# A change to a kernel

A Trainium2 kernel in raw Bass. Each change is traced through the code before it is run; then its result is given, and at the end why.

## The inputs

From the reference program:

~~~python
kernel_name = 'mk_xattn_seq_d2_seqx_r8_81db83'
~~~

The reference program's inputs, by name, type and shape:

~~~text
x: float32 [64, 64, 256]
ctx_2048: float32 [64, 64, 256]
mask_1x1xSxS2_fc1: float32 [1, 1, 64, 64]
mask_Bx1xSxS2_ff1: float32 [64, 1, 64, 64]
L0_xattn_ln1_s: float32 [256]
L0_xattn_ln1_b: float32 [256]
L0_xattn_w_qkv: float32 [256, 768]
L0_xattn_b_qkv: float32 [768]
L0_xattn_w_ao: float32 [256, 256]
L0_xattn_b_ao: float32 [256]
L0_xattn_ln2_s: float32 [256]
L0_xattn_ln2_b: float32 [256]
L0_xattn_w_q: float32 [256, 256]
L0_xattn_b_q: float32 [256]
L0_xattn_w_kv: float32 [256, 512]
L0_xattn_b_kv: float32 [512]
L0_xattn_w_co: float32 [256, 256]
L0_xattn_b_co: float32 [256]
L0_xattn_ln3_s: float32 [256]
L0_xattn_ln3_b: float32 [256]
L0_xattn_w1: float32 [256, 1024]
L0_xattn_b1: float32 [1024]
L0_xattn_w2: float32 [1024, 256]
L0_xattn_b2: float32 [256]
L1_xattn_ln1_w: float32 [256]
L1_xattn_ln1_b: float32 [256]
L1_xattn_ln2_w: float32 [256]
L1_xattn_ln2_b: float32 [256]
L1_xattn_maa_x: float32 [256]
L1_xattn_maa_w1: float32 [256, 160]
L1_xattn_maa_w2: float32 [5, 32, 256]
L1_xattn_maa_stack: float32 [1, 5, 256]
L1_xattn_time_decay: float32 [256]
L1_xattn_td_w1: float32 [256, 64]
L1_xattn_td_w2: float32 [64, 256]
L1_xattn_u: float32 [32, 8, 1]
L1_xattn_Wr: float32 [256, 256]
L1_xattn_Wk: float32 [256, 256]
L1_xattn_Wv: float32 [256, 256]
L1_xattn_Wg: float32 [256, 256]
L1_xattn_Wo: float32 [256, 256]
L1_xattn_gn_w: float32 [256]
L1_xattn_gn_b: float32 [256]
L1_xattn_ffn_maa_k: float32 [256]
L1_xattn_ffn_maa_r: float32 [256]
L1_xattn_Wfk: float32 [256, 256]
L1_xattn_Wfr: float32 [256, 256]
L1_xattn_Wfv: float32 [256, 256]
~~~

## The kernel

This version passes the check below. Parts that the changes do not touch are left out, as marked.

~~~python
import concourse.bass as bass
from concourse import mybir
from contextlib import ExitStack
import numpy as np
FP32 = mybir.dt.float32
ALU = mybir.AluOpType
ACT = mybir.ActivationFunctionType
AX = mybir.AxisListType
B, S, C = 64, 64, 256
P = 128
HALVES = C // P
TILES = B * S // P
BPT = P // S
NH, HD = 16, 16
PAIRS = NH // 2
POOL_GROUPS, ACT_GROUPS = (0, 1), (2, 3)
PW = 2 * HD + 2
F1 = 4 * C
EPS = 1e-5
MASKED = 10000.0
RH, RS = 32, 8
HPH = RH // HALVES
DM, DD, NMIX = 32, 64, 5
COLS = {}
for _name, _n in (("ln1_s", 2), ("ln1_b", 2), ("b_q_self", 2), ("b_k_self", 2), ("b_v_self", 2),
                  ("ln2_s", 2), ("ln2_b", 2), ("b_q_cross", 2), ("b_k_cross", 2), ("b_v_cross", 2),
                  ("ln3_s", 2), ("ln3_b", 2), ("b1", 8), ("r_ln1_w", 2), ("r_ln1_b", 2),
                  ("r_ln2_w", 2), ("r_ln2_b", 2), ("maa_x", 2), ("maa_stack", 2 * NMIX),
                  ("time_decay", 2), ("u", 2), ("gn_w", 2), ("gn_b", 2), ("ffn_maa_k", 2),
                  ("ffn_maa_r", 2)):
    COLS[_name] = (sum(n for _, n in COLS.values()), _n)
NCOLS = sum(n for _, n in COLS.values())
def ds(t, n):
    return bass.ds(t * n, n)
def later(n):
    return not isinstance(n, int) or n > 0
class Core:
    pass
def semaphores(nc, ctx, *names):
    return [ctx.enter_context(nc.semaphore(n)) for n in names]
def col(core, name, i):
# ... lines 42 to 63 stand in the diff
            nc.gpsimd.memset(core.eps[:, :], EPS).then_inc(prepared, 1)
            nc.gpsimd.memset(core.k_heads[:, :, :, :], 0.0).then_inc(prepared, 1)
            pool.wait_ge(prepared, 3)
            for e in range(2):
                for b in range(BPT):
# ... lines 69 to 113 stand in the diff
        block = ctx.enter_context(nc.Block())
# ... lines 115 to 120 stand in the diff
            nc.vector.tensor_tensor(b, mean_even, mean_odd, ALU.subtract)
            nc.vector.tensor_tensor(core.neg_mean[:, :], mean_even, mean_odd, ALU.add).then_inc(step, 1)
            dve.wait_ge(step, 1)
            nc.vector.tensor_tensor(b, b, b, ALU.mult).then_inc(step, 1)
            dve.wait_ge(step, 2)
            nc.vector.tensor_scalar(b, b, 0.25, None, ALU.mult).then_inc(step, 1)
            dve.wait_ge(step, 3)
            nc.vector.scalar_tensor_tensor(out=c, in0=a, scalar=1.0 / C, in1=b, op0=ALU.mult,
                                           op1=ALU.add).then_inc(var_ready, 1)
            dve.wait_ge(std_ready, 1)
            nc.vector.reciprocal(core.rstd[:, :], a).then_inc(step, 1)
            dve.wait_ge(step, 4)
            nc.vector.scalar_tensor_tensor(out=core.neg_mean[:, :], in0=core.neg_mean[:, :], scalar=-0.5,
                                           in1=core.rstd[:, :], op0=ALU.mult, op1=ALU.mult)
        @block.scalar
        def _(act):
            act.wait_ge(var_ready, 1)
            nc.scalar.activation(a, c, ACT.Sqrt, bias=core.eps[:, :]).then_inc(std_ready, 1)
def attention_phase(core, cross):
    nc = core.nc
    kind = "cross" if cross else "self"
    n = int(cross)
    ln_s, ln_b = ("ln2_s", "ln2_b") if cross else ("ln1_s", "ln1_b")
    wq, q0 = (core.w["w_q"], 0) if cross else (core.w["w_qkv"], 0)
    wk, k0 = (core.w["w_kv"], 0) if cross else (core.w["w_qkv"], C)
    wv, v0 = (core.w["w_kv"], C) if cross else (core.w["w_qkv"], 2 * C)
    wo = core.w["w_co"] if cross else core.w["w_ao"]
    with ExitStack() as ctx:
        def sb(name, shape):
            return ctx.enter_context(nc.sbuf_tensor(f"{kind}_{name}", shape, FP32))
# ... lines 151 to 156 left out
        probs = sb("probs", [P, NH * S])
        zT = sb("zT", [P, PAIRS, P])
        row_max = sb("row_max", [P, NH])
        recip = sb("recip", [P, NH])
        heads = sb("heads", [P, C])
        headsT = sb("headsT", [P, HALVES, P])
        encT = sb("encT", [P, HALVES, P]) if cross else None
        kvT = encT if cross else lnT
        tr, qk, vv, proj = (core.banks[i] for i in (0, 1, 2, 7))
        tr, trh = tr[:, 0:C], tr[:, C:2 * C]
        scores = core.psum[:, 3 * 512:5 * 512].rearrange("p (h k) -> p h k", k=S)
        outs = core.psum[:, 3 * 512:5 * 512].rearrange("p (r n) -> p r n", n=P)
        pT = core.psum[:, 5 * 512:7 * 512]
# ... lines 170 to 175 stand in the diff
         k_spread_act) = semaphores(nc, ctx, *(f"{kind}_{s}" for s in names))
        block = ctx.enter_context(nc.Block())
        def there(t):
            return not isinstance(t, int) or t < TILES
        if cross:
            @block.sync
            def _(sp):
                def load(t):
                    sp.dma_start(encT[:, :, :], core.dram["enc"][:, :, ds(t, P)]).then_inc(enc_loaded, 16)
                load(0)
                with sp.Fori(1, TILES) as t:
                    sp.wait_ge(v_ready, t)
                    load(t)
        def spread_keys(eng, groups):
            for g in groups:
                rows = slice(32 * g, 32 * (g + 1))
                last = eng.tensor_tensor(
                    k_heads[rows, :, 2 * g:2 * g + 2, :],
                    kT[rows, :, :].unsqueeze(2).to_broadcast([32, HALVES * BPT, 2, S]),
                    core.parity[rows, :].unsqueeze(1).unsqueeze(3).to_broadcast([32, HALVES * BPT, 2, S]), ALU.mult)
            return last
        @block.gpsimd
        def _(pool):
            def add_bias(t):
                pool.wait_ge(xn_ready, t + 1)
                if later(t):
                    pool.wait_ge(k_spread_pool, t)
                xt = core.x[:, ds(t, C)]
                nc.gpsimd.tensor_tensor(xt, xt, core.rows[:, n, :], ALU.add).then_inc(bias_added, 1)
            def spread(t):
                pool.wait_ge(bias_added, t + 1)
                pool.wait_ge(k_copied, t + 1)
                spread_keys(nc.gpsimd, POOL_GROUPS).then_inc(k_spread_pool, 1)
            add_bias(0)
            spread(0)
            with pool.Fori(1, TILES) as t:
                add_bias(t)
                spread(t)
        @block.tensor
        def _(pe):
            def transpose_in(t):
# ... lines 217 to 221 left out
                for half in range(HALVES):
                    last = nc.tensor.transpose(tr[:, half * P:(half + 1) * P], xn[:, half * P:(half + 1) * P],
                                               core.ident[:, :])
                last.then_inc(xnT_ready, 1)
            def project_qk(t):
                pe.wait_ge(ln_ready, t + 1)
                if cross:
                    pe.wait_ge(enc_loaded, 16 * t + 16)
                for dst, w, c0, src in ((0, wq, q0, lnT), (HALVES, wk, k0, kvT)):
# ... lines 231 to 322 left out
        def _(act):
            def normalise(t):
                if later(t):
                    act.wait_ge(xnT_ready, t)
                nc.scalar.activation(xn[:, :], core.x[:, ds(t, C)], ACT.Identity, scale=core.rstd[:, ds(t, 1)],
                                     bias=core.neg_mean[:, ds(t, 1)]).then_inc(xn_ready, 1)
# ... lines 329 to 338 left out
            def copy_qk(t):
# ... lines 340 to 343 left out
                for half in range(HALVES):
                    last = nc.scalar.activation(
                        kT[:, half * BPT:(half + 1) * BPT, :].rearrange("p b k -> p (b k)"),
                        qk[:, (HALVES + half) * P:(HALVES + half + 1) * P], ACT.Identity,
                        bias=col(core, f"b_k_{kind}", half))
# ... lines 349 to 353 left out
            def spread(t, g):
                act.wait_ge(k_copied, t + 1)
                rows = slice(32 * g, 32 * (g + 1))
                for e in range(2):
                    last = nc.scalar.activation(k_heads[rows, :, 2 * g + e, :], kT[rows, :, :], ACT.Copy,
                                                scale=core.parity[rows, e:e + 1])
                last.then_inc(k_spread_act, 1)
            def copy_values(t):
# ... lines 362 to 364 left out
                for e in range(2):
                    for b in range(BPT):
                        a = b * PW + e * HD
                        last = nc.scalar.activation(
                            core.vpad[e * S:(e + 1) * S, :, a:a + HD],
# ... lines 370 to 386 left out
            def copy_heads(t):
# ... lines 388 to 390 left out
                for half in range(HALVES):
                    last = nc.scalar.activation(headsT[:, half, :], trh[:, half * P:(half + 1) * P], ACT.Identity,
                                                bias=col(core, f"b_v_{kind}", half))
                last.then_inc(headsT_copied, 1)
            def body(t):
# ... lines 396 to 399 left out
                    copy_heads(t - 1)
                if there(t + 2):
                    copy_qk(t + 2)
                    spread(t + 2, ACT_GROUPS[0])
                if there(t + 1):
                    copy_values(t + 1)
                if there(t + 2):
                    spread(t + 2, ACT_GROUPS[1])
                if there(t + 1):
                    exps(t + 1)
                if there(t + 3):
                    normalise(t + 3)
# ... lines 412 to 417 stand in the diff
            copy_values(0)
            copy_ln(1)
            normalise(2)
            copy_qk(1)
            for g in ACT_GROUPS:
                spread(1, g)
            exps(0)
            body(0)
            with act.Fori(1, TILES - 3) as t:
                body(t)
            for t in range(TILES - 3, TILES):
                body(t)
            copy_heads(TILES - 1)
        @block.vector
        def _(dve):
            def apply_mask(t):
                mask = core.cross_mask[:, ds(t, S)] if cross else core.self_mask[:, :]
# ... lines 435 to 437 left out
                nc.vector.tensor_tensor(z[:, :, :], scores, mask.unsqueeze(1).to_broadcast([P, NH, S]),
                                        ALU.mult).then_inc(masked, 1)
            def subtract_max(t):
                bias = core.cross_bias[:, ds(t, S)] if cross else core.self_bias[:, :]
                dve.wait_ge(masked, t + 1)
                nc.vector.tensor_tensor(z[:, :, :], z[:, :, :], bias.unsqueeze(1).to_broadcast([P, NH, S]),
                                        ALU.add).then_inc(biased, 1)
# ... lines 445 to 449 left out
            def divide(t):
                dve.wait_ge(out_ready, t + 1)
                for b in range(BPT):
                    rows = slice(b * S, (b + 1) * S)
                    last = nc.vector.reciprocal(recip[rows, :].rearrange("p (r e) -> p r e", e=2),
                                                outs[rows, :, b * PW + 2 * HD:(b + 1) * PW])
# ... lines 456 to 459 left out
                for b in range(BPT):
                    rows = slice(b * S, (b + 1) * S)
                    last = nc.vector.tensor_tensor(
                        heads[rows, :].rearrange("p (r e d) -> p r e d", e=2, d=HD),
                        outs[rows, :, b * PW:b * PW + 2 * HD].rearrange("p r (e d) -> p r e d", e=2),
                        recip[rows, :].rearrange("p (r e) -> p r e", e=2).unsqueeze(3).to_broadcast([S, PAIRS, 2, HD]),
                        ALU.mult)
                last.then_inc(heads_ready, 1)
            def add_residual(t):
                xt = core.x[:, ds(t, C)]
                dve.wait_ge(proj_ready, t + 1)
                dve.wait_ge(bias_added, t + 1)
                nc.vector.tensor_tensor(xt, proj[:, 0:C], xt, ALU.add).then_inc(x_ready, 1)
                dve.wait_ge(x_ready, t + 1)
                nc.vector.bn_stats(core.stats[:, ds(t, 6)], xt)
            def body(t):
                if there(t + 1):
                    apply_mask(t + 1)
                    subtract_max(t + 1)
# ... lines 479 to 484 stand in the diff
            with dve.Fori(1, TILES - 1) as t:
                body(t)
            body(TILES - 1)
            add_residual(TILES - 1)
def gelu_phase(core):
    nc = core.nc
    n4 = 4
    runs, hidden = TILES // n4, F1 // P
    w1, w2 = core.w["w1"], core.w["w2"]
    with ExitStack() as ctx:
        def sb(name, shape):
            return ctx.enter_context(nc.sbuf_tensor(f"gelu_{name}", shape, FP32))
# ... lines 497 to 503 left out
        (xn_ready, xnT_ready, ln_ready, up_ready, gelu_ready, down_ready, x_ready,
         bias_added) = semaphores(nc, ctx, *(f"gelu_{s}" for s in names))
        block = ctx.enter_context(nc.Block())
        @block.gpsimd
        def _(pool):
            with pool.Fori(0, runs) as s:
                pool.wait_ge(xn_ready, s + 1)
                xs = core.x[:, ds(s, n4 * C)].rearrange("p (j c) -> p j c", j=n4)
                nc.gpsimd.tensor_tensor(xs, xs, core.rows[:, 2, :].unsqueeze(1).to_broadcast([P, n4, C]),
                                        ALU.add).then_inc(bias_added, 1)
        @block.tensor
        def _(pe):
            def transpose(s):
# ... lines 517 to 519 left out
                for half in range(HALVES):
                    for j in range(n4):
                        last = nc.tensor.transpose(tr[half][:, j * P:(j + 1) * P],
                                                   xn[:, j, half * P:(half + 1) * P], core.ident[:, :])
                last.then_inc(xnT_ready, 1)
            def up(s):
                pe.wait_ge(ln_ready, s + 1)
                for h in range(hidden):
                    if h >= len(up_banks) or later(s):
                        pe.wait_ge(gelu_ready, s * hidden + h + 1 - len(up_banks))
                    for kb in range(HALVES):
                        last = nc.tensor.matmul(up_banks[h % len(up_banks)], w1[:, kb, h * P:(h + 1) * P],
                                                lnT[:, kb, :], start=(kb == 0), stop=(kb == HALVES - 1))
                    last.then_inc(up_ready, 1)
            def down(s):
# ... lines 535 to 537 left out
                for j in range(n4):
                    for h in range(hidden):
                        last = nc.tensor.matmul(down_banks[j // 2][:, (j % 2) * C:(j % 2 + 1) * C],
                                                hT[:, h, j * P:(j + 1) * P], w2[:, h, :],
# ... lines 542 to 555 left out
        def _(act):
            def copy_in(s):
                act.wait_ge(xnT_ready, s + 1)
                for half in range(HALVES):
                    last = nc.scalar.activation(lnT[:, half, :], tr[half], ACT.Identity,
                                                scale=col(core, "ln3_s", half), bias=col(core, "ln3_b", half))
                last.then_inc(ln_ready, 1)
            def gelus(s):
                if later(s):
                    act.wait_ge(down_ready, 2 * s)
                for h in range(hidden):
                    act.wait_ge(up_ready, s * hidden + h + 1)
                    nc.scalar.activation(hT[:, h, :], up_banks[h % len(up_banks)], ACT.Gelu_apprx_tanh,
                                         bias=col(core, "b1", h)).then_inc(gelu_ready, 1)
            copy_in(0)
            gelus(0)
            copy_in(1)
            with act.Fori(1, runs - 1) as s:
                gelus(s)
                copy_in(s + 1)
            gelus(runs - 1)
        @block.vector
        def _(dve):
            def normalise(s):
                if later(s):
                    dve.wait_ge(xnT_ready, s)
                for j in range(n4):
                    t = s * n4 + j
                    last = nc.vector.tensor_scalar(xn[:, j, :], core.x[:, ds(t, C)], core.rstd[:, ds(t, 1)],
                                                   core.neg_mean[:, ds(t, 1)], ALU.mult, ALU.add)
                last.then_inc(xn_ready, 1)
            def add_residual(s):
                for j in range(n4):
                    t = s * n4 + j
                    if j % 2 == 0:
                        dve.wait_ge(down_ready, 2 * s + j // 2 + 1)
                    if j == 0:
                        dve.wait_ge(bias_added, s + 1)
                    xt = core.x[:, ds(t, C)]
                    nc.vector.tensor_tensor(xt, down_banks[j // 2][:, (j % 2) * C:(j % 2 + 1) * C], xt,
                                            ALU.add).then_inc(x_ready, 1)
                for j in range(n4):
                    t = s * n4 + j
                    dve.wait_ge(x_ready, t + 1)
                    nc.vector.bn_stats(core.stats[:, ds(t, 6)], core.x[:, ds(t, C)])
            normalise(0)
            normalise(1)
            add_residual(0)
            with dve.Fori(1, runs - 1) as s:
                normalise(s + 1)
                add_residual(s)
            add_residual(runs - 1)
MIX = (1, 0, 3, 2, 4)
NW, NK, NR, NV, NG = range(NMIX)
# ... lines 610 to 617 left out
def group(n):
    q, part = divmod(n, JQ // JG)
    return q % HALVES, q // HALVES * JQ + part * JG
def recurrence_phase(core):
    nc = core.nc
    w = core.w
    with ExitStack() as ctx:
        def sb(name, shape):
            return ctx.enter_context(nc.sbuf_tensor(f"rec_{name}", shape, FP32))
# ... lines 627 to 654 left out
        sem = dict(zip(names, semaphores(nc, ctx, *(f"rec_{n}" for n in names))))
# ... lines 656 to 659 left out
        block = ctx.enter_context(nc.Block())
# ... lines 661 to 669 left out
        def _(pool):
            def step_back(s):
                pool.wait_ge(xa_ready, s + 1)
                if later(s):
                    pool.wait_ge(mixed_ready, s * NMIX)
                nc.gpsimd.tensor_tensor(sx[:, :, :, :].rearrange("p h b t -> p (h b) t"),
                                        xa[:, :, :, 0:S].rearrange("p h b t -> p (h b) t"),
                                        xa[:, :, :, 1:S + 1].rearrange("p h b t -> p (h b) t"),
                                        ALU.subtract).then_inc(sx_ready, 1)
            def make_bonus(s, u):
                pool.wait_ge(copied, s * 3 + 2)
                if later(s):
                    pool.wait_ge(bonus_sum_ready, s)
                nc.gpsimd.tensor_tensor(bonus[:, :, :], rT[:, u, :, :],
                                        kT[:, u, :, :, :].rearrange("p h b t -> p h (b t)"),
                                        ALU.mult).then_inc(bonus_ready, 1)
            def mixes(s):
                for m in range(NMIX):
                    pool.wait_ge(mixed_ready, s * NMIX + m + 1)
                    if m >= 2:
                        pool.wait_ge(proj_ready, s * NMIX + m - 1)
                    nc.gpsimd.tensor_tensor(
                        xm[:, m % 2, :, :].rearrange("p h (b t) -> p (h b) t", t=S),
                        mixed[:, m % 2, :, :].rearrange("p h (b t) -> p (h b) t", t=S),
                        xa[:, :, :, 1:S + 1].rearrange("p h b t -> p (h b) t"), ALU.add).then_inc(xm_ready, 1)
            def body(s, u, more, _):
                if more:
                    step_back(s + 1)
                make_bonus(s, u)
                if more:
                    mixes(s + 1)
            step_back(0)
            mixes(0)
            bodies(pool, body)
        @block.tensor
        def _(pe):
# ... lines 706 to 725 left out
            def mix(s, m):
# ... lines 727 to 731 left out
                rows = slice(f * DM, (f + 1) * DM) if f < 4 else slice(0, DM)
                w2, x = (core.maa_w2a, mixer_a) if f < 4 else (core.maa_w2b, mixer_b)
# ... lines 734 to 787 left out
            def spread(s, u, n):
# ... lines 789 to 798 left out
            def sum_heads(s, q):
# ... lines 800 to 803 left out
                for jl in range(JQ):
                    rows = slice(jl * RH, (jl + 1) * RH)
# ... lines 806 to 847 left out
        def _(act):
# ... lines 849 to 856 left out
            def copy_in(s):
# ... lines 858 to 860 left out
                for half in range(HALVES):
                    last = nc.scalar.activation(xa[:, half, :, 1:S + 1],
                                                tr[:, half * RT:(half + 1) * RT].rearrange("p (b t) -> p b t", t=S),
                                                ACT.Identity, scale=col(core, "r_ln1_w", half),
                                                bias=col(core, "r_ln1_b", half))
                last = nc.scalar.activation(xa[:, :, :, 0], core.state_rows[:, 1, :, ds(s, RB)], ACT.Copy)
                last.then_inc(xa_ready, 1)
            def mixer(s):
                act.wait_ge(mixer_ready, s + 1)
                nc.scalar.activation(mixer_a[:, :], small[:, 0:RT], ACT.Tanh)
                nc.scalar.activation(mixer_b[:, :], small[0:DM, RT:2 * RT], ACT.Tanh).then_inc(mixer_tanh, 1)
            def copy(s, u, m):
                act.wait_ge(proj_ready, s * NMIX + m + 1)
                bank = proj_banks[m % 2]
                if m == NW:
                    nc.scalar.activation(decay_in[:, :], tr[0:DD, 0:RT], ACT.Tanh).then_inc(decay_tanh, 1)
# ... lines 877 to 881 left out
                else:
                    dst = rT if m == NR else vT
                    nc.scalar.activation(dst[:, u, :, :].rearrange("p h t -> p (h t)"), bank, ACT.Copy).then_inc(copied, 1)
            def decay(s, u):
                act.wait_ge(decay_ready, s + 1)
                for half in range(HALVES):
                    last = nc.scalar.activation(decay_exp[:, half * RB:(half + 1) * RB, :].rearrange("p b t -> p (b t)"),
                                                tr[:, half * RT:(half + 1) * RT], ACT.Exp,
                                                bias=col(core, "time_decay", half))
# ... lines 891 to 893 left out
            def square(s):
# ... lines 895 to 897 left out
                nc.scalar.activation(o_sq[:, :], core.o[:, ds(s, CH * C)], ACT.Square).then_inc(sq_ready, 1)
# ... lines 899 to 928 left out
        def _(dve):
# ... lines 930 to 948 left out
            def gate(s):
                dve.wait_ge(gate_ready, s + 1)
                nc.vector.scalar_tensor_tensor(out=core.gate[:, ds(s, HALVES * RT)], in0=gate_tanh[:, :], scalar=1.0,
                                               in1=proj_banks[NG % 2], op0=ALU.add, op1=ALU.mult).then_inc(gate_done, 1)
            def recur(s, u, n):
# ... lines 954 to 962 left out
                nc.vector.tensor_tensor(
                    st[:, n, :, :, 1:S], v_bank.rearrange("p (j b t) -> p j b t", j=JG, t=S)[:, :, :, 0:S - 1],
                    kT[:, u, half, :, 0:S - 1].unsqueeze(1).to_broadcast([P, JG, RB, S - 1]),
                    ALU.mult).then_inc(kv_ready, 1)
# ... lines 967 to 974 left out
                nc.vector.tensor_tensor(states, states, rT[:, u, half, :].unsqueeze(1).to_broadcast([P, JG, RT]),
                                        ALU.mult).then_inc(read_ready, 1)
            def add_bonus(s, u):
                dve.wait_ge(bonus_sum_ready, s + 1)
                nc.vector.tensor_tensor(bonus_v[:, :, :], vT[:, u, :, :],
                                        tr[:, 0:RT].unsqueeze(1).to_broadcast([P, HALVES, RT]),
                                        ALU.mult).then_inc(o_bonus, 1)
            def add_up(s):
# ... lines 983 to 986 left out
                nc.vector.tensor_tensor(o[:, :], o_bank, bonus_v[:, :, :].rearrange("p h t -> p (h t)"),
                                        ALU.add).then_inc(o_ready, 1)
            def centre(s):
                dve.wait_ge(oT_ready, s + 1)
                nc.vector.tensor_reduce(out=mean[:, :].rearrange("p (c h) -> p c h", c=CH),
                                        in_=small.rearrange("p (c j h) -> p c h j", c=CH, j=RS),
                                        op=ALU.add, axis=AX.X).then_inc(mean_ready, 1)
# ... lines 994 to 1000 left out
            def sum_squares(s):
                dve.wait_ge(sq_ready, s + 1)
                nc.vector.tensor_reduce(out=core.var[:, ds(s, CH * RH)].rearrange("p (c h) -> p c h", c=CH),
                                        in_=o_sq[:, :].rearrange("p (c j h) -> p c h j", c=CH, j=RS),
                                        op=ALU.add, axis=AX.X).then_inc(var_stored, 1)
# ... lines 1006 to 1045 left out
def gate_phase(core):
    nc = core.nc
    with ExitStack() as ctx:
        def sb(name, shape):
            return ctx.enter_context(nc.sbuf_tensor(f"gate_{name}", shape, FP32))
        rstd = sb("rstd", [P, TILES * RH])
        on = sb("on", [P, 2, CH * C])
# ... lines 1053 to 1055 left out
        (std_ready, rstd_ready, on_ready, onT_ready, onT_copied, y_ready, proj_ready, x_ready) = semaphores(
            nc, ctx, *(f"gate_{s}" for s in ("std_ready", "rstd_ready", "on_ready", "onT_ready", "onT_copied",
                                             "y_ready", "proj_ready", "x_ready")))
        block = ctx.enter_context(nc.Block())
        @block.tensor
        def _(pe):
            def transpose(s, u):
                pe.wait_ge(on_ready, s + 1)
                if later(s - 1):
                    pe.wait_ge(onT_copied, s - 1)
                for half in range(HALVES):
                    for c in range(CH):
                        a = half * RT + c * P
                        last = nc.tensor.transpose(tr[u][:, a:a + P], on[:, u, c * C + half * P:c * C + (half + 1) * P],
                                                   core.ident[:, :])
                last.then_inc(onT_ready, 1)
            def project(s, u):
                pe.wait_ge(y_ready, s + 1)
                if later(s - 1):
                    pe.wait_ge(x_ready, s - 1)
                for c in range(CH):
                    for kb in range(HALVES):
                        a = kb * RT + c * P
                        last = nc.tensor.matmul(proj[u][:, c * C:(c + 1) * C], yT[:, u, a:a + P], core.w["WoT"][:, kb, :],
                                                start=(kb == 0), stop=(kb == HALVES - 1))
                last.then_inc(proj_ready, 1)
            def body(s, u):
                if run_there(s + 2):
                    transpose(s + 2, u)
                project(s, u)
            transpose(0, 0)
            transpose(1, 1)
            run_pairs(pe, body)
        @block.scalar
        def _(act):
            def copy(s, u):
                act.wait_ge(onT_ready, s + 1)
                if later(s - 1):
                    act.wait_ge(y_ready, s - 1)
                for half in range(HALVES):
                    last = nc.scalar.activation(onT[:, u, half * RT:(half + 1) * RT],
                                                tr[u][:, half * RT:(half + 1) * RT],
                                                ACT.Identity, scale=col(core, "gn_w", half), bias=col(core, "gn_b", half))
                last.then_inc(onT_copied, 1)
            nc.scalar.activation(rstd[:, :], core.var[:, :], ACT.Sqrt, scale=1.0 / RS,
                                 bias=core.eps[:, :]).then_inc(std_ready, 1)
            run_pairs(act, copy)
        @block.vector
        def _(dve):
            def scale(s, u):
# ... lines 1106 to 1108 left out
                nc.vector.tensor_tensor(on[:, u, :].rearrange("p (c j h) -> p c j h", c=CH, j=RS),
                                        core.o[:, ds(s, CH * C)].rearrange("p (c j h) -> p c j h", c=CH, j=RS),
                                        heads.unsqueeze(2).to_broadcast([P, CH, RS, RH]), ALU.mult).then_inc(on_ready, 1)
            def gate(s, u):
# ... lines 1113 to 1115 left out
                nc.vector.scalar_tensor_tensor(out=yT[:, u, :], in0=onT[:, u, :], scalar=0.5,
                                               in1=core.gate[:, ds(s, HALVES * RT)], op0=ALU.mult,
                                               op1=ALU.mult).then_inc(y_ready, 1)
            def add_residual(s, u):
                dve.wait_ge(proj_ready, s + 1)
                xs = core.x[:, ds(s, CH * C)]
                nc.vector.tensor_tensor(xs, proj[u], xs, ALU.add).then_inc(x_ready, 1)
# ... lines 1123 to 1146 left out
def channel_phase(core, out):
    nc = core.nc
    w = core.w
    with ExitStack() as ctx:
        def sb(name, shape):
            return ctx.enter_context(nc.sbuf_tensor(f"ch_{name}", shape, FP32))
# ... lines 1153 to 1162 left out
        (xn_ready, xnT_ready, xc_ready, first_slot, sx_ready, mixed_ready, key_ready, relu_ready, kk_ready, recept_ready,
         rr_ready, value_ready, rv_ready, out_ready, stored) = semaphores(nc, ctx, *(f"ch_{n}" for n in names))
        block = ctx.enter_context(nc.Block())
        @block.sync
        def _(sp):
            with sp.Fori(0, RUNS) as s:
                sp.wait_ge(out_ready, s + 1)
                sp.dma_start(out[:, ds(s, CH * C)], core.x[:, ds(s, CH * C)]).then_inc(stored, 16)
            sp.wait_ge(stored, 16 * RUNS)
        @block.gpsimd
        def _(pool):
            def square(s, u):
                pool.wait_ge(relu_ready, s + 1)
                if later(s):
                    pool.wait_ge(kk_ready, s)
                if later(s - 1):
                    pool.wait_ge(value_ready, s - 1)
                nc.gpsimd.tensor_tensor(kk[:, u, :], relu[:, u, :], relu[:, u, :], ALU.mult).then_inc(kk_ready, 1)
            run_pairs(pool, square)
        @block.tensor
        def _(pe):
# ... lines 1184 to 1235 left out
        def _(act):
            def copy_in(s, u):
                act.wait_ge(xnT_ready, s + 1)
                if later(s - 1):
                    act.wait_ge(mixed_ready, s - 1)
                for half in range(HALVES):
                    last = nc.scalar.activation(xc[:, u, half, :, 1:S + 1],
                                                tr[u][:, half * RT:(half + 1) * RT].rearrange("p (b t) -> p b t", t=S),
                                                ACT.Identity, scale=col(core, "r_ln2_w", half),
                                                bias=col(core, "r_ln2_b", half))
                last.then_inc(xc_ready, 1)
            def nonlinear(s, u):
                act.wait_ge(key_ready, s + 1)
                if later(s - 1):
                    act.wait_ge(kk_ready, s - 1)
                nc.scalar.activation(relu[:, u, :], key[u], ACT.Relu).then_inc(relu_ready, 1)
                act.wait_ge(recept_ready, s + 1)
                if later(s - 1):
                    act.wait_ge(out_ready, s - 1)
                nc.scalar.activation(rr[:, u, :], recept[u], ACT.Sigmoid).then_inc(rr_ready, 1)
            def body(s, u):
                if run_there(s + 2):
                    copy_in(s + 2, u)
                if run_there(s + 1):
                    nonlinear(s + 1, 1 - u)
            copy_in(0, 0)
            copy_in(1, 1)
            nonlinear(0, 0)
            run_pairs(act, body)
        @block.vector
        def _(dve):
# ... lines 1267 to 1274 left out
            def shift(s, u):
                nc.vector.tensor_copy(xc[:, u, :, :, 0], core.state_rows[:, 0, :, ds(s, RB)]).then_inc(first_slot, 1)
# ... lines 1277 to 1286 left out
                for half in range(HALVES):
                    for dst, name in ((xk, "ffn_maa_k"), (xr, "ffn_maa_r")):
                        last = nc.vector.scalar_tensor_tensor(
                            out=dst[:, u, half, :].rearrange("p (b t) -> p b t", t=S), in0=sx[:, half, :, :],
                            scalar=col(core, name, half), in1=xc[:, u, half, :, 1:S + 1], op0=ALU.mult, op1=ALU.add)
                last.then_inc(mixed_ready, 1)
            def finish(s, u):
                dve.wait_ge(value_ready, s + 1)
                dve.wait_ge(rr_ready, s + 1)
                nc.vector.tensor_tensor(rr[:, u, :], value[u], rr[:, u, :], ALU.mult).then_inc(rv_ready, 1)
                dve.wait_ge(rv_ready, s + 1)
                xs = core.x[:, ds(s, CH * C)]
                nc.vector.tensor_tensor(xs, rr[:, u, :], xs, ALU.add).then_inc(out_ready, 1)
# ... lines 1300 to 1313 left out
FIRST_WEIGHTS = {"w_qkv": (2, 3 * C), "w_ao": (2, C), "w_q": (2, C), "w_kv": (2, 2 * C), "w_co": (2, C),
                 "w1": (2, F1), "w2": (8, C)}
SECOND_WEIGHTS = {"maa_w1": (2, NMIX * DM), "td_w1": (2, DD), "WrT": (2, C), "WkT": (2, C), "WvT": (2, C),
                  "WgT": (2, C), "WoT": (2, C), "WfkT": (2, C), "WfrT": (2, C), "WfvT": (2, C)}
def build(nc, dram, out):
    core = Core()
    core.nc, core.dram = nc, dram
    with ExitStack() as ctx:
        def sb(name, shape, scope=ctx):
            return scope.enter_context(nc.sbuf_tensor(name, shape, FP32))
        def weights(table, scope):
            for k, (kb, n) in table.items():
                core.weights[k] = sb(k, [P, kb * n], scope)
                core.w[k] = core.weights[k][:, :].rearrange("p (k n) -> p k n", k=kb)
        core.weights, core.w = {}, {}
        core.x = sb("x", [P, TILES * C])
        core.cols = sb("cols", [P, NCOLS])
        core.ident = sb("ident", [P, P])
        core.stats = sb("stats", [P, TILES * 6])
        core.norm_tmp = sb("norm_tmp", [P, 3, TILES])
        core.neg_mean = sb("neg_mean", [P, TILES])
        core.rstd = sb("rstd", [P, TILES])
# ... lines 1336 to 1341 stand in the diff
            core.q_bias = sb("q_bias", [P, 2, HALVES], first)
            core.k_heads = sb("k_heads", [P, HALVES * BPT, PAIRS, S], first)
            core.self_mask = sb("self_mask", [P, S], first)
            core.self_bias = sb("self_bias", [P, S], first)
            core.cross_mask = sb("cross_mask", [P, TILES * S], first)
            core.cross_bias = sb("cross_bias", [P, TILES * S], first)
# ... lines 1348 to 1371 stand in the diff
        channel_phase(core, out)
def lay_out(inputs):
    a = {k: np.asarray(v) for k, v in inputs.items()}
    L0, L1 = "L0_xattn_", "L1_xattn_"
    def per_channel(v):
        return v.reshape(-1, P).T
    def by_value_column(v):
        return v.reshape(RH, RS, -1).swapaxes(0, 1).reshape(v.shape)
    def rows(w):
        return np.ascontiguousarray(w.reshape(-1, P, w.shape[1]).transpose(1, 0, 2).reshape(P, -1))
    b_qkv, b_kv = a[L0 + "b_qkv"], a[L0 + "b_kv"]
    vectors = {"ln1_s": a[L0 + "ln1_s"], "ln1_b": a[L0 + "ln1_b"], "b_q_self": b_qkv[:C], "b_k_self": b_qkv[C:2 * C],
               "b_v_self": b_qkv[2 * C:], "ln2_s": a[L0 + "ln2_s"], "ln2_b": a[L0 + "ln2_b"],
               "b_q_cross": a[L0 + "b_q"], "b_k_cross": b_kv[:C], "b_v_cross": b_kv[C:], "ln3_s": a[L0 + "ln3_s"],
# ... lines 1386 to 1391 left out
    ctx = a["ctx_2048"]
    p = np.arange(P)
    out = {
        "x": rows(a["x"].reshape(B * S, C)),
        "cols": np.ascontiguousarray(np.concatenate([per_channel(vectors[k]) for k in COLS], axis=1)),
        "rows": np.ascontiguousarray(np.stack([a[L0 + "b_ao"], a[L0 + "b_co"], a[L0 + "b2"]])),
        "enc": np.ascontiguousarray(ctx.reshape(B * S, HALVES, P).transpose(2, 1, 0)),
        "cross_mask": rows(a["mask_Bx1xSxS2_ff1"].reshape(B * S, S)),
        "self_mask": np.ascontiguousarray(np.concatenate([a["mask_1x1xSxS2_fc1"].reshape(S, S)] * 2)),
        "ident": np.eye(P, dtype=np.float32),
        "parity": np.ascontiguousarray(((p[:, None] // HD) % 2 == np.arange(2)[None, :]).astype(np.float32)),
    }
    to_rows = [p[None, :] % RH == half * HPH + p[:, None] // RS for half in range(HALVES)]
    out["head_sum"] = np.ascontiguousarray(np.stack(to_rows, axis=1).astype(np.float32))
    out["spread"] = np.ascontiguousarray(np.stack(
        [(to_rows[half].T & (p[:, None] // RH == jl)).astype(np.float32) for half in range(HALVES) for jl in range(JQ)],
        axis=1))
    out["maa_w2"] = np.ascontiguousarray(a[L1 + "maa_w2"].reshape(NMIX * DM, C))
    out["td_w2"] = np.ascontiguousarray(a[L1 + "td_w2"])
    out["state_rows"] = np.ascontiguousarray(ctx[:, 0:2, :].reshape(B, 2, HALVES, P).transpose(3, 1, 2, 0))
    out["state0"] = np.ascontiguousarray(
        ctx[:, 2:2 + RS, :].reshape(B, HALVES, P, RS).transpose(2, 1, 3, 0).reshape(P, HALVES * RS, B))
    for k in FIRST_WEIGHTS:
        out[k] = rows(a[L0 + k])
    for k in SECOND_WEIGHTS:
# ... lines 1417 to 1419 left out
        out[k] = rows(by_value_column(w.T) if k == "WoT" else w.T) if k[0] == "W" else rows(w)
    return out
def kernel(**inputs):
# ... lines 1423 to 1426 left out
    dram = {k: nc.dram_tensor(f"in_{k}", v.shape, mybir.dt.from_np(v.dtype), kind="ExternalInput").ap()
# ... lines 1428 to 1432 left out
~~~

## The check

Each version is built for the chip and then run in the instruction-level simulator with its race detector on. The run must end, and the outputs must be finite and agree with the reference within bounds. A version can fail by a data race, a semaphore race, a deadlock, NaN or inf, wrong values, a read of memory that it has not written, or a refusal by the build. The simulator fills memory that was never written with NaN and refuses most reads of bytes that still belong to an earlier tile.

## Change 1, to the kernel above

~~~diff
--- before.py
+++ after.py
@@ -42,22 +42,37 @@
     return core.cols[:, COLS[name][0] + i:COLS[name][0] + i + 1]
 def load_phase(core, dram):
     nc = core.nc
+    whole = {name: (core.weights[name][:, :], dram[name]) for name in (*FIRST_WEIGHTS, *SECOND_WEIGHTS)}
+    bias_rows = [(core.rows[:, n, :], dram["rows"][n:n + 1, :].partition_broadcast(P)) for n in range(3)]
+    loads = {
+        "self": [(core.cols[:, :], dram["cols"]), (core.ident[:, :], dram["ident"]), whole["w_qkv"],
+                 (core.parity[:, :], dram["parity"]), (core.self_mask[:, :], dram["self_mask"]), *bias_rows,
+                 whole["w_ao"]],
+        "cross": [(core.cross_mask[:, :], dram["cross_mask"]), whole["w_q"], whole["w_kv"], whole["w_co"]],
+        "gelu": [whole["w1"], whole["w2"]],
+        "recurrent": [(core.head_sum[:, :, :], dram["head_sum"]), (core.spread[:, :, :], dram["spread"]),
+                      (core.maa_w2a[:, :], dram["maa_w2"][0:P, :]), (core.maa_w2b[:, :], dram["maa_w2"][P:P + DM, :]),
+                      (core.td_w2[:, :], dram["td_w2"]), (core.state_rows[:, :, :, :], dram["state_rows"]),
+                      (core.state0[:, :, :], dram["state0"])] + [whole[name] for name in SECOND_WEIGHTS],
+    }
+    core.load_counts = {phase: 16 * len(group) for phase, group in loads.items()}
     with ExitStack() as ctx:
-        loaded, prepared = semaphores(nc, ctx, "loaded", "prepared")
+        x_loaded, prepared = semaphores(nc, ctx, "x_loaded", "prepared")
         block = ctx.enter_context(nc.Block())
-        loads = [(core.x[:, :], dram["x"]), (core.cols[:, :], dram["cols"]), (core.ident[:, :], dram["ident"]),
-                 (core.parity[:, :], dram["parity"]),
-                 (core.self_mask[:, :], dram["self_mask"]), (core.cross_mask[:, :], dram["cross_mask"])]
-        for name in FIRST_WEIGHTS:
-            loads.append((core.weights[name][:, :], dram[name]))
-        for n in range(3):
-            loads.append((core.rows[:, n, :], dram["rows"][n:n + 1, :].partition_broadcast(P)))
-        split = len(loads) // 2
+        parts = 4
+        n = TILES // parts
         @block.sync
         def _(sp):
-            for dst, src in loads[:split]:
-                sp.dma_start(dst, src).then_inc(loaded, 16)
-            sp.wait_ge(loaded, 16 * len(loads))
+            for i in range(parts):
+                cols = slice(i * n * C, (i + 1) * n * C)
+                sp.dma_start(core.x[:, cols], dram["x"][:, cols]).then_inc(x_loaded, 16)
+            for phase in ("cross", "gelu", "recurrent"):
+                for dst, src in loads[phase]:
+                    sp.dma_start(dst, src).then_inc(core.loaded[phase], 16)
+        @block.scalar
+        def _(act):
+            for dst, src in loads["self"]:
+                act.dma_start(dst, src).then_inc(core.loaded["self"], 16)
         @block.gpsimd
         def _(pool):
             nc.gpsimd.memset(core.vpad[:, :, :], 0.0).then_inc(prepared, 1)
@@ -69,45 +84,13 @@
                     a = b * PW + 2 * HD + e
                     nc.gpsimd.memset(core.vpad[e * S:(e + 1) * S, :, a:a + 1], 1.0).then_inc(prepared, 1)
             pool.wait_ge(prepared, 7)
-        @block.scalar
-        def _(act):
-            for dst, src in loads[split:]:
-                act.dma_start(dst, src).then_inc(loaded, 16)
         @block.vector
         def _(dve):
-            dve.wait_ge(loaded, 16 * len(loads))
-            for n, q in enumerate(("b_q_self", "b_q_cross")):
-                a = COLS[q][0]
-                nc.vector.tensor_scalar_mul(core.q_bias[:, n, :], core.cols[:, a:a + 2], HD ** -0.5)
-            for bias, mask in ((core.self_bias, core.self_mask), (core.cross_bias, core.cross_mask)):
-                nc.vector.tensor_scalar(bias[:, :], mask[:, :], -1.0, MASKED, ALU.add, ALU.mult)
-    with ExitStack() as ctx:
-        [stats_of] = semaphores(nc, ctx, "first_stats")
-        block = ctx.enter_context(nc.Block())
-        @block.vector
-        def _(dve):
-            with dve.Fori(0, TILES) as t:
-                nc.vector.bn_stats(core.stats[:, ds(t, 6)], core.x[:, ds(t, C)])
-def load_second_phase(core, dram):
-    nc = core.nc
-    with ExitStack() as ctx:
-        [loaded] = semaphores(nc, ctx, "second_loaded")
-        block = ctx.enter_context(nc.Block())
-        loads = [(core.head_sum[:, :, :], dram["head_sum"]), (core.spread[:, :, :], dram["spread"]),
-                 (core.maa_w2a[:, :], dram["maa_w2"][0:P, :]), (core.maa_w2b[:, :], dram["maa_w2"][P:P + DM, :]),
-                 (core.td_w2[:, :], dram["td_w2"]), (core.state_rows[:, :, :, :], dram["state_rows"]),
-                 (core.state0[:, :, :], dram["state0"])]
-        loads += [(core.weights[name][:, :], dram[name]) for name in SECOND_WEIGHTS]
-        @block.sync
-        def _(sp):
-            for dst, src in loads[0::2]:
-                sp.dma_start(dst, src).then_inc(loaded, 16)
-            sp.wait_ge(loaded, 16 * len(loads))
-        @block.scalar
-        def _(act):
-            for dst, src in loads[1::2]:
-                act.dma_start(dst, src).then_inc(loaded, 16)
-def norm_phase(core, name):
+            for i in range(parts):
+                dve.wait_ge(x_loaded, 16 * (i + 1))
+                with dve.Fori(i * n, (i + 1) * n) as t:
+                    nc.vector.bn_stats(core.stats[:, ds(t, 6)], core.x[:, ds(t, C)])
+def norm_phase(core, name, phase=None):
     nc = core.nc
     with ExitStack() as ctx:
         step, var_ready, std_ready = semaphores(nc, ctx, f"{name}_step", f"{name}_var_ready", f"{name}_std_ready")
@@ -115,6 +98,10 @@
         st = core.stats[:, :].rearrange("p (t s) -> p t s", s=6)
         mean_even, m2_even, mean_odd, m2_odd = (st[:, :, i] for i in (1, 2, 4, 5))
         a, b, c = (core.norm_tmp[:, i, :] for i in range(3))
+        if phase:
+            @block.sync
+            def _(sp):
+                sp.wait_ge(core.loaded[phase], core.load_counts[phase])
         @block.vector
         def _(dve):
             nc.vector.tensor_tensor(a, m2_even, m2_odd, ALU.add)
@@ -170,6 +157,7 @@
         names = ("xn_ready xnT_ready ln_ready qk_ready v_ready q_copied v_copied scores_ready masked biased max_ready "
                  "shifted probs_ready probsT_ready probsT_copied out_ready recip_ready heads_ready headsT_ready "
                  "headsT_copied proj_ready x_ready bias_added enc_loaded k_copied k_spread_pool k_spread_act").split()
+        [prepared] = semaphores(nc, ctx, f"{kind}_prepared")
         (xn_ready, xnT_ready, ln_ready, qk_ready, v_ready, q_copied, v_copied, scores_ready, masked, biased, max_ready,
          shifted, probs_ready, probsT_ready, probsT_copied, out_ready, recip_ready, heads_ready, headsT_ready,
          headsT_copied, proj_ready, x_ready, bias_added, enc_loaded, k_copied, k_spread_pool,
@@ -412,6 +400,7 @@
             normalise(0)
             copy_ln(0)
             normalise(1)
+            act.wait_ge(prepared, 1)
             copy_qk(0)
             for g in ACT_GROUPS:
                 spread(0, g)
@@ -479,6 +468,11 @@
                 divide(t)
                 if later(t):
                     add_residual(t - 1)
+            b_q = COLS[f"b_q_{kind}"][0]
+            nc.vector.tensor_scalar_mul(core.q_bias[:, n, :], core.cols[:, b_q:b_q + 2], HD ** -0.5).then_inc(prepared, 1)
+            mask, bias = (core.cross_mask, core.cross_bias) if cross else (core.self_mask, core.self_bias)
+            nc.vector.tensor_scalar(bias[:, :], mask[:, :], -1.0, MASKED, ALU.add, ALU.mult).then_inc(prepared, 1)
+            dve.wait_ge(prepared, 2)
             apply_mask(0)
             subtract_max(0)
             body(0)
@@ -1336,6 +1330,15 @@
         core.eps = sb("eps", [P, 1])
         core.psum = ctx.enter_context(nc.psum_tensor("psum", [P, 8 * 512], FP32))
         core.banks = [core.psum[:, i * 512:(i + 1) * 512] for i in range(8)]
+        core.head_sum = sb("head_sum", [P, HALVES, P])
+        core.spread = sb("spread", [P, RS, P])
+        core.maa_w2a, core.maa_w2b = sb("maa_w2a", [P, C]), sb("maa_w2b", [DM, C])
+        core.td_w2 = sb("td_w2", [DD, C])
+        core.state_rows = sb("state_rows", [P, 2, HALVES, B])
+        core.state0 = sb("state0", [P, HALVES * RS, B])
+        weights(SECOND_WEIGHTS, ctx)
+        phases = ("self", "cross", "gelu", "recurrent")
+        core.loaded = dict(zip(phases, semaphores(nc, ctx, *(f"{phase}_weights_loaded" for phase in phases))))
         with ExitStack() as first:
             core.rows = sb("rows", [P, 3, C], first)
             core.parity = sb("parity", [P, 2], first)
@@ -1348,24 +1351,16 @@
             core.vpad = sb("vpad", [P, PAIRS, P], first)
             weights(FIRST_WEIGHTS, first)
             load_phase(core, dram)
-            norm_phase(core, "norm1")
+            norm_phase(core, "norm1", "self")
             attention_phase(core, False)
-            norm_phase(core, "norm2")
+            norm_phase(core, "norm2", "cross")
             attention_phase(core, True)
-            norm_phase(core, "norm3")
+            norm_phase(core, "norm3", "gelu")
             gelu_phase(core)
-        core.head_sum = sb("head_sum", [P, HALVES, P])
-        core.spread = sb("spread", [P, RS, P])
-        core.maa_w2a, core.maa_w2b = sb("maa_w2a", [P, C]), sb("maa_w2b", [DM, C])
-        core.td_w2 = sb("td_w2", [DD, C])
-        core.state_rows = sb("state_rows", [P, 2, HALVES, B])
-        core.state0 = sb("state0", [P, HALVES * RS, B])
         core.o = sb("o", [P, TILES * C])
         core.gate = sb("gate", [P, TILES * C])
         core.var = sb("var", [P, TILES * RH])
-        weights(SECOND_WEIGHTS, ctx)
-        load_second_phase(core, dram)
-        norm_phase(core, "norm4")
+        norm_phase(core, "norm4", "recurrent")
         recurrence_phase(core)
         gate_phase(core)
         norm_phase(core, "norm5")
~~~

### Trace

1. Hunks in diff order.
 - `load_phase`: loads are grouped into `self`, `cross`, `gelu`, `recurrent` with `core.load_counts`. `x` arrives in four DMAs on `x_loaded`. The `self` loads are issued from scalar, the rest from sync.
 - Same function: the final wait for all loads, `q_bias`, both biases and `load_second_phase` go. `bn_stats` runs in four loops.
 - `norm_phase`: new `phase` argument; sync waits on `core.loaded[phase]`.
 - `attention_phase`: new `prepared` semaphore; DVE computes `q_bias` and the bias; ACT waits for 1.
 - `build`: the second-phase tensors, `SECOND_WEIGHTS` and four semaphores are created before `first`; the norm calls name their phases.

2. Space. TILES = 32.
 - Persistent tensors: x 32768 + cols 256 + ident 512 + stats 768 + norm_tmp 384 + 128 + 128 + 4 = 34948 bytes per partition.
 - Second-phase tensors: 1024 + 4096 + 1024 + 1024 + 1024 + 1024 + 4096 = 13312. `SECOND_WEIGHTS`: (320 + 128 + 8·512)·4 = 18176. Together 31488.
 - `first`: 3072 + 8 + 16 + 8192 + 512 + 16384 + 4096 + 32768 of weights = 65048.
 - Total 131484 before phase tensors. The visible attention ones are a few 4 KiB tiles, and the largest expected gelu one, `hT`, is about 16 KiB. Against roughly 208 KiB this is far from the limit. The recurrence phase holds the same set as before.

3. Names. Does everything that `load_phase` reads exist when it is called? `core.head_sum` through `core.state0`, `weights(SECOND_WEIGHTS, ctx)` and `core.loaded` precede `with ExitStack() as first`; `weights(FIRST_WEIGHTS, first)` precedes `load_phase(core, dram)`. The comprehension variables `n` and `group` stay local. The later `n = TILES // parts` = 8 is what the DVE loop uses.

4. Phase counts. `self` holds cols, ident, w_qkv, parity, self_mask, three bias rows and w_ao: 9 loads, 144. `cross` 4, 64. `gelu` 2, 32. `recurrent` 7 + 10 = 17, 272. Each count is the total of all increments on its own semaphore, so reaching it needs every DMA in full.

5. Are moved loads read before their wait? `norm_phase` on DVE and ACT uses `stats`, `norm_tmp`, `eps`, `neg_mean` and `rstd`, none of which is loaded by a weight group. The first readers of cols, ident, parity, self_mask and rows are in `attention_phase(core, False)`, in the block after the one where sync executes `sp.wait_ge(core.loaded[phase], core.load_counts[phase])`. `cross_mask` and `w_kv` come after norm2, `w1` and `w2` after norm3, the recurrent ones after norm4. This rests on a block ending with all engines joined, on which the passing code's own phase-to-phase reads also depend. The freed `first` tensors have all been waited for by norm3.

6. `prepared` in attention. DVE issues `tensor_scalar_mul` on `core.q_bias[:, n, :]` (+1), then the bias (+1), then `dve.wait_ge(prepared, 2)`. ACT executes `act.wait_ge(prepared, 1)` before `copy_qk(0)`. Could the second increment satisfy ACT's wait? Both come from one engine, and the Trainium skill's VectorE page calls its queue strict FIFO, with the next op starting after the pipe empties. So value 1 means `q_bias` is written. DVE waits for nothing before these two, so no cycle forms. Operands are SBUF and fp32. `subtract_max(0)` reads the bias after the wait for 2. The body of `copy_qk` is partly left out; whether `q_bias` has another reader is not printed.

7. `x_loaded`. Sync runs
 `sp.dma_start(core.x[:, cols], dram["x"][:, cols]).then_inc(x_loaded, 16)`
 for i = 0..3 with no wait between, so four DMAs of [128, 2048] fp32 (1 MiB each) are in flight on one semaphore. DVE runs
 `dve.wait_ge(x_loaded, 16 * (i + 1))`
 at 16, 32, 48, 64, and after each, eight `bn_stats` over tiles 8i..8i+7.

8. Is value 16 proof that part 0 has landed? The Trainium skill's DMA page says that a DMA is spread over up to 16 SDMA engines which finish independently, each posting +1, and that completion is not FIFO per issuing engine. With 128 partitions k = 16. Suppose engines 0–14 have finished part 0 and engine 0 has finished part 1 as well: the count is 15 + 1 = 16, while engine 15's partitions of part 0 (92–95, 124–127) are still in flight. DVE passes the first wait and `bn_stats` of tile 0 reads those partitions of `core.x[:, 0:256]`. The page names this very pattern, two in-flight DMAs sharing one semaphore, and asks for one semaphore per in-flight slot.

9. Does some other line order them? Sync has no `wait_ge` between the four issues, and all four on the SP queue do not help, because completion is not FIFO per issuing engine. Only i = 3 is sound: 64 is the full total. At 32, parts 0–1 can be mixed with 2 and 3; at 48, parts 0–2 with 3. Contrast `enc_loaded`: there `sp.wait_ge(v_ready, t)` precedes `load(t)`, so one load at a time is outstanding. `stored` and the removed `loaded` were waited for only at their totals.

10. Remaining places. Freeing `x_loaded` at the block's end follows the wait for 64. The `gpsimd` memsets of `vpad`, `eps` and `k_heads` are unchanged and touch none of the loaded tensors. In the cross phase, `enc` loads queue on sync after its norm2 wait. The four `Fori` loops start at 0, 8, 16, 24 and together cover 0..31.

11. Weighing. Space, names, phase counts and `prepared` hold. The fault is the three intermediate waits on `x_loaded`: increments from different DMAs can meet them, in the first block, before anything else suspect. The same lack of order exposes `core.x` to `bn_stats` as a data race, or as a read of unwritten bytes, but the cause is on the semaphore itself and is visible on every schedule to a detector that checks which increments can satisfy a wait. The forecast is a semaphore race; the remaining doubt is whether the simulator treats DMAs of one queue as completing in order.

Verdict before the run: it fails with a semaphore race (chance of passing: 14 in 100).

### Result

The version failed with a semaphore race.

~~~text
SemaphoreRace: DVE (I-105) waits for semaphore $104 x_loaded >= 16, which can be met by SP (I-52) (incremented it to 16) and also by SP (I-55) (incremented it to 64): on hardware the wait may pass after either.
~~~

## Trying a fix

Steps 7 and 8 found this fault. DVE (I-105) is the first `dve.wait_ge(x_loaded, 16 * (i + 1))`; SP (I-52) and SP (I-55), at 16 and 64, fit the first and last of the four `x` DMAs. Each part needs its own semaphore.

~~~diff
--- before.py
+++ after.py
@@ -58,7 +58,7 @@
     core.load_counts = {phase: 16 * len(group) for phase, group in loads.items()}
     with ExitStack() as ctx:
-        x_loaded, prepared = semaphores(nc, ctx, "x_loaded", "prepared")
+        parts = 4
+        prepared, *x_loaded = semaphores(nc, ctx, "prepared", *(f"x_loaded_{i}" for i in range(parts)))
         block = ctx.enter_context(nc.Block())
-        parts = 4
         n = TILES // parts
         @block.sync
@@ -66,5 +66,5 @@
             for i in range(parts):
                 cols = slice(i * n * C, (i + 1) * n * C)
-                sp.dma_start(core.x[:, cols], dram["x"][:, cols]).then_inc(x_loaded, 16)
+                sp.dma_start(core.x[:, cols], dram["x"][:, cols]).then_inc(x_loaded[i], 16)
             for phase in ("cross", "gelu", "recurrent"):
                 for dst, src in loads[phase]:
@@ -88,5 +88,5 @@
         def _(dve):
             for i in range(parts):
-                dve.wait_ge(x_loaded, 16 * (i + 1))
+                dve.wait_ge(x_loaded[i], 16)
                 with dve.Fori(i * n, (i + 1) * n) as t:
                     nc.vector.bn_stats(core.stats[:, ds(t, 6)], core.x[:, ds(t, C)])
~~~

Each semaphore now gets 16 from one DMA only, so its wait for 16 covers exactly the columns that the next eight `bn_stats` read. The phase adds three semaphores and no SBUF. The grouped weight loads are waited for only at their totals. What remains is a hidden second fault, in loads that outlive their block or in `prepared`, whose two increments both come from DVE in order. A pass is expected. Chance of passing: 88 in 100.

The patched version passed the check.

The pass confirms that four semaphores, each waited for at its own full 16, remove the race; the patched version was not run on a chip. The patch cures the fault and gives up nothing: the four DMAs still go out with no wait between them, and `bn_stats` still starts part by part. No other printed wait on DMAs in flight together stops below its total.

## Why change 1 failed

Up to 16 DMA engines finish independently, each adding part of the 16, so DMAs in flight on one semaphore can fill a partial count together; only the full total proves that they have landed. This is on the Trainium skill's DMA page. Before the change, `loaded` was waited for only at its total.

A run on a chip could read stale data: the page reports stale partitions observed on trn2 in one test program with this pattern. This kernel on a chip: not run.

The trace in hindsight. The forecast before the first run was right. Steps 7 to 9 decided it, and they hold.

Step 6 has one false citation: "VectorE page calls its queue strict FIFO". The TensorE and PSUM pages say that; the VectorE page adds that an op which is not held starts before the pipe empties.

The byte totals (34948, 31488, 65048, 131484) and the load counts 9, 4, 2 and 17 recount correctly.

Step 5 rests on blocks joining all engines, and step 9's `enc_loaded` contrast on left-out `v_ready` lines.

The result settles step 11's doubt: same-queue order does not excuse the wait. The data race on `core.x` named there goes with the shared semaphore. The patched version keeps the `prepared` wait unchanged and passed.

To carry over. When one load is split into several DMAs so that compute can start early, check each wait below the semaphore's total: if several DMAs on that semaphore are in flight, the partial count does not prove that a given one of them has landed. Give each its own semaphore, or issue the later DMA only after a wait for the earlier one's full count, or wait for the total.
